# A change to a kernel

A Trainium2 kernel in raw Bass. Each change is traced through the code before it is run; then its result is given, and at the end why.

## The kernel

This version passes the check below. Parts that the changes do not touch are left out, as marked.

~~~python
from contextlib import ExitStack
import concourse.bass as bass
from concourse import mybir
ALU = mybir.AluOpType
ACT = mybir.ActivationFunctionType
F32 = mybir.dt.float32
F32R = mybir.dt.float32r
BF16 = mybir.dt.bfloat16
F8 = mybir.dt.float8e4
AX_X = mybir.AxisListType.X
P = 128
HEADS = 16
LN_EPS = 1e-5
BLOCK = 32
FP6_MAX = 7.5
MX_EPS = 1e-30
TO_E4M3 = 64.0
TIE_DOWN = -(2.0 ** -21) / TO_E4M3
def adaln_block(nc, x, wq, bq, wk, bk, wv, bv, wo, bo, wf, bf, cond, wmod, out):
    B, L, D = x.shape
    NT = L // P
    NC = D // P
    DH = D // HEADS
    HC = HEADS // NC
    INV_SCALE = 1.0 / float(DH) ** 0.5
    NB = D // BLOCK
    MODS = wmod.shape[1] // D
    assert P % DH == 0 and L == 512 and D == 256
    OFFS = [0]
    while 2 * max(OFFS[-1], 1) < L or OFFS[-1] == 0:
        OFFS.append(max(1, 2 * OFFS[-1]))
    NO = len(OFFS)
    assert NO == 10
# ... lines 34 to 39 stand in the diff
    NADD = NO - 1
    LAST_POOL = [3, 4, 5]
# ... lines 42 to 44 left out
    NSPLIT = 3
    NX1 = 3
# ... lines 47 to 50 left out
    with ExitStack() as ctx:
        def sb(name, shape, dt=F32):
            return ctx.enter_context(nc.sbuf_tensor(name, shape, dt))
        def sem(name):
            return ctx.enter_context(nc.semaphore(name))
        ps01, ps23, ps45, ps67 = (ctx.enter_context(nc.psum_tensor(f"ps{i}", [P, 2, 512], F32)) for i in range(4))
        ident = sb("ident", [P, P])
# ... lines 58 to 61 left out
        ones3 = sb("ones3", [NSPLIT, L], BF16)
        w_raw = sb("w_raw", [P, 5, NC, D])
        wT = sb("wT", [P, 5, NC, D])
        bias_rows = sb("bias_rows", [3 * NC, P])
        bias_cols = sb("bias_cols", [P, 3 * NC])
# ... lines 67 to 71 left out
        pv_buf = sb("pv_buf", [P, RING + NRING, NT, D])
# ... lines 73 to 75 left out
        bias_att = sb("bias_att", [NSPLIT, D], BF16)
        bias_ffn = sb("bias_ffn", [NSPLIT, D], BF16)
# ... lines 78 to 84 left out
        dump = sb("dump", [P, NT, D])
# ... lines 86 to 92 left out
        v_mean = sb("v_mean", [P, NC])
        attnT = w_raw[:, 0:2, :, :].rearrange("p a c k -> p (a c k)").rearrange("p (c l) -> p c l", l=L)
        sum1, negmean1, sq1, var1, rstd1, shift1 = (sb(nm, [P, NT]) for nm in
                                                    ("sum1", "negmean1", "sq1", "var1", "rstd1", "shift1"))
        sum2, negmean2, sq2, var2, rstd2, shift2 = (sb(nm, [P, NT]) for nm in
# ... lines 98 to 100 left out
        prod = sb("prod", [P, NO, NC, L])
        score_buf = sb("score_buf", [P, 2 * L])
        s_sb, s2_sb = score_buf[:, 0:L], score_buf[:, L:2 * L]
        d = score_buf[:, 0:NT * NS * HEADS].rearrange("p (t s h) -> p t s h", s=NS, h=HEADS)
# ... lines 105 to 111 stand in the diff
        scores = ps67[:, :, :].rearrange("p k (t c) -> p (k t) c", c=TCOL)[:, :, 0:NS * HEADS].rearrange(
            "p t (s h) -> p t s h", h=HEADS)
        wo_g = sb("wo_g", [P, NC, D])
        wf_g = sb("wf_g", [P, NC, D])
        x_res = sb("x_res", [P, NT, D])
        x1 = sb("x1", [P, NX1, NT, D])
# ... lines 118 to 123 stand in the diff
        xdT = w_raw[:, 2:4, :, :].rearrange("p a c k -> p (a c k)").rearrange("p (c l) -> p c l", l=L)
        outb = sb("outb", [P, NT, D])
        cond_sb, cond_e, cond_r, silu = (h2[0:B, i, :] for i in range(NT))
        brow = zq[0:B, 0:2 * D].rearrange("b (i c) -> b i c", c=D)
        sgn, mag = outb[0:B, 0:2, :], outb[0:B, 2:4, :]
# ... lines 129 to 134 stand in the diff
        s_spill = sem("modulation_spilled")
        s_const = sem("constants_made")
        s_cset = sem("setup_dve_step")
        s_aset = sem("setup_act_step")
        s_pset = sem("setup_pe_step")
        s_wTe = sem("weights_transposed")
# ... lines 141 to 148 left out
        s_xres = sem("x_res_loaded")
        s_out = sem("out_stored")
# ... lines 151 to 154 left out
        s_ln2 = sem("layer_norm2_act_step")
        s_ln2d = sem("layer_norm2_dve_step")
        s_var2 = sem("layer_norm2_variance_ready")
        s_rs2 = sem("layer_norm2_pool_step")
# ... lines 159 to 166 stand in the diff
        s_hcen = sem("centred_h_ready")
        s_vp = sem("v_in_psum")
# ... lines 169 to 172 left out
        s_prod = sem("qk_products_ready")
# ... lines 174 to 179 left out
        s_d = sem("scores_less_max")
        s_e = sem("exps_ready")
        s_w = sem("weights_normalised")
# ... lines 183 to 186 left out
        s_vm = sem("v_mean_ready")
        s_attp = sem("attention_in_psum")
# ... lines 189 to 194 stand in the diff
        s_x1n = sem("x1_norm_ready")
        s_mod = sem("x1_norm_scaled")
        s_h2 = sem("h2_ready")
        s_z = sem("zq_ready")
        s_q8 = sem("q8_ready")
# ... lines 200 to 214 stand in the diff
        TAIL = LAST - 3
        def has(i):
            return 0 <= i < B
        def upto(i):
            return min(max(i, 0), B)
        def by_token(ps):
            return ps[:, :, :].rearrange("p k (t c) -> p (k t) c", c=D)
        def over(small, n):
            return small.unsqueeze(2).broadcast_to([small.shape[0], small.shape[1], n])
# ... lines 224 to 240 left out
        def _(sp):
# ... lines 242 to 275 left out
            def load_row_ga(b):
                if b > 0:
                    sp.wait_ge(s_wog, b)
# ... lines 279 to 292 stand in the diff
                sp.dma_start(tokens(v_dram.ap()[b % 2, P:]), v_base[:, b % 2, :, :]).then_inc(s_vout, 16)
                sp.wait_ge(s_vout, 16 * b + 16)
            def shift_v(b, n):
                i = SHIFTED.index(n)
                if b > 0:
                    sp.wait_ge(s_pv, NO * (b - 1) + n + 1)
                first = P - OFFS[n]
                sp.dma_start(v_shift[:, i, :, :],
                             tokens(v_dram.ap()[b % 2, first:first + L])).then_inc(s_shift[i], 16)
            def store(b):
                sp.wait_ge(s_outb, 2 * b + 2)
                sp.dma_start(tokens(out[b]), outb[:, :, :]).then_inc(s_out, 16)
            def store_last(half_):
                sp.wait_ge(s_outb, 2 * LAST + half_ + 1)
# ... lines 307 to 375 left out
        def _(pool):
# ... lines 377 to 402 left out
            nc.gpsimd.tensor_tensor(fold[:, :].rearrange("p (i h) -> p i h", h=HEADS), first, second,
                                    ALU.add).then_inc(s_const, 1)
            def split_gated_biases():
                pool.wait_ge(s_cset, SETUP_ROWS)
                nc.gpsimd.tensor_copy(split8[:, 0], gated8[:, :, :]).then_inc(s_split, 1)
                pool.wait_ge(s_split, 1)
                nc.gpsimd.tensor_tensor(rest8[:, :, :], gated8[:, :, :], split8[:, 0], ALU.subtract).then_inc(s_split, 1)
# ... lines 410 to 412 left out
                nc.gpsimd.tensor_tensor(rest8[:, :, :], rest8[:, :, :], split8[:, 1], ALU.subtract).then_inc(s_split, 1)
                pool.wait_ge(s_split, 4)
                nc.gpsimd.tensor_copy(split8[:, 2], rest8[:, :, :]).then_inc(s_split, 1)
            def gate_projection(b):
                pool.wait_ge(s_rowga, 16 * b + 16)
# ... lines 418 to 424 stand in the diff
                pool.wait_ge(s_rowgb, 16 * b + 16)
                if b == 0:
                    pool.wait_ge(s_wTe, 5)
                else:
                    pool.wait_ge(s_ffp, 2 * b)
                nc.gpsimd.tensor_tensor(wf_g[:, :, :], wT[:, 4, :, :],
                                        row_gb[:, :, :].broadcast_to([P, NC, D]), ALU.mult).then_inc(s_wfg, 1)
            def rstd_before(b):
# ... lines 433 to 436 left out
                pool.wait_ge(s_rs1, NRS1 * b + 1)
                nc.gpsimd.tensor_tensor(shift1[:, :], negmean1[:, :], rstd1[:, :], ALU.mult).then_inc(s_rs1, 1)
# ... lines 439 to 443 left out
            def add(b, n):
                t = tiles_of(n)
                pool.wait_ge(s_pv, NO * b + n + 1)
                if n > 1:
                    pool.wait_ge(s_add, NADD * b + n - 1)
                dst = pv_buf[:, b % 2, t:NT, :]
                nc.gpsimd.tensor_tensor(dst, dst, ring(b, n)[:, t:NT, :], ALU.add).then_inc(s_add, 1)
            def add_last(n):
                pool.wait_ge(s_pv, NO * LAST + n + 1)
# ... lines 453 to 455 left out
                nc.gpsimd.tensor_tensor(dst, dst, ring(LAST, n), ALU.add).then_inc(s_add, 1)
            for b in STEPS:
# ... lines 458 to 461 left out
                if has(b - 3):
                    gate_ffn(b - 3)
                if has(b):
                    add(b, 1)
# ... lines 466 to 477 stand in the diff
                    add(b, 7)
                    add(b, 8)
                    add(b, 9)
# ... lines 481 to 493 left out
        def _(pe):
# ... lines 495 to 507 left out
            def weight_transposes(i):
# ... lines 509 to 516 left out
                for k in range(NC):
                    for c in range(NC):
                        mm = nc.tensor.transpose(ps[:, k, P * c:P * c + P], w_raw[:, i, c, P * k:P * k + P],
                                                 ident[:, :])
                mm.then_inc(s_pset, 1)
            weight_transposes(1)
            weight_transposes(0)
            pe.wait_ge(s_cset, 5)
            for j in range(2 * NC):
                mm = nc.tensor.transpose(ps23[:, 1, B * j:B * j + B], mod[:, j // NC, P * (j % NC):P * (j % NC) + P],
                                         ident[0:B, 0:B])
            pe.wait_ge(s_small, 48)
            mm = nc.tensor.transpose(ps23[:, 1, 64:64 + 3 * NC], bias_rows[:, :], ident[0:3 * NC, 0:3 * NC])
            mm.then_inc(s_pset, 1)
            def other_modulation():
                pe.wait_ge(s_wmod[1], 16)
                pe.wait_ge(s_wTe, 2)
# ... lines 534 to 539 stand in the diff
                if b == 0:
                    pe.wait_ge(s_cset, SETUP_COLS)
                else:
                    pe.wait_ge(s_v, NC * b - c)
                for t in range(NT):
                    mm = nc.tensor.transpose(ps23[:, c, P * t:P * t + P], x_norm[:, t, P * c:P * c + P], ident[:, :])
                mm.then_inc(s_hTp, 1)
            def k_rows(b, j):
                if j == 1:
                    pe.wait_ge(s_hT, NC * (b + 1))
                    if b == 0:
                        pe.wait_ge(s_wTe, 1)
                    if b == 1:
                        pe.wait_ge(s_s, 2)
                for k in range(NC):
                    mm = nc.tensor.matmul(ps23[:, j, :], wT[:, 1, k, P * j:P * j + P], hT[:, k, :],
                                          start=(k == 0), stop=(k == NC - 1))
                mm.then_inc(s_kp, 1)
# ... lines 558 to 571 stand in the diff
                    pe.wait_ge(s_wTe, 3)
                    pe.wait_ge(s_k, NC)
# ... lines 574 to 576 left out
                for k2 in (1, 0):
                    for t in (2 * k2, 2 * k2 + 1):
                        col = TILE[t][1]
                        for k in range(NC):
                            mm = nc.tensor.matmul(ps23[:, k2, col:col + D], h_cen[:, k, P * t:P * t + P],
# ... lines 582 to 610 stand in the diff
                if which == 0:
                    if b == 0:
                        pe.wait_ge(s_const, CONST_ALL)
# ... lines 614 to 617 left out
                if which < 2:
                    for c in range(NC):
                        for g, n in enumerate(SETS[which]):
                            mm = nc.tensor.matmul(ps23[32 * g:32 * g + 32, 1, :], sel_sum[:, which, c, :],
                                                  prod[:, n, c, :], start=(c == 0 and which == 0),
                                                  stop=(c == NC - 1 and which == 1), skip_group_check=True)
                else:
# ... lines 625 to 629 left out
                    for c in range(NC):
                        for i, n in enumerate(SETS[which]):
                            g = 2 * c + i
                            mm = nc.tensor.matmul(ps23[32 * g:32 * g + 32, 0, :], sel_sum[:, 0, c, :],
                                                  prod[:, n, c, :], start=True, stop=True, skip_group_check=True)
                if which:
# ... lines 636 to 651 stand in the diff
                for t in range(NT):
                    col = TCOL * (t % 2) + P
                    mm = nc.tensor.matmul(ps67[:, t // 2, col:col + 2 * HEADS], s2_sb[:, P * t:P * t + P], fold[:, :],
                                          start=True, stop=True, skip_group_check=True)
# ... lines 656 to 677 stand in the diff
                    pe.wait_ge(s_prod, NO * B)
                    pe.wait_ge(s_xdT, b)
                for t in range(NT):
                    for c in range(NC):
                        mm = nc.tensor.transpose(ps[:, c, P * t:P * t + P], xd[:, t, P * c:P * c + P], ident[:, :])
                mm.then_inc(s_xdTp, 1)
            def ffn(b, half_):
                ps = ps67 if b < TAIL else ps23
# ... lines 686 to 704 stand in the diff
                if pre:
# ... lines 706 to 727 stand in the diff
                    weight_transposes(4)
                if pre:
                    head_sums(b + 1, 0)
                if post:
                    ffn(b - 3, 0)
                    ffn(b - 3, 1)
# ... lines 734 to 745 stand in the diff
            ffn(LAST - 3, 1)
            v_means(LAST)
            xd_transposes(LAST - 2)
# ... lines 749 to 759 left out
        def _(act):
# ... lines 761 to 774 left out
            def sums_before(b):
# ... lines 776 to 778 left out
                ins.then_inc(s_ln1, 1)
            def squares_before(b):
                act.wait_ge(s_ln1, NLN1 * (b - 1) + 1)
                act.wait_ge(s_rs1, NRS1 * b)
                nc.scalar.activation(negmean1[:, :], sum1[:, :], ACT.Copy, scale=-1.0 / D).then_inc(s_ln1, 1)
                act.wait_ge(s_ln1, NLN1 * (b - 1) + 2)
                for t in range(NT):
                    ins = nc.scalar.activation(dump[:, t, :], x_in[:, t, :], ACT.Square, bias=negmean1[:, t:t + 1],
                                               accum_out=sq1[:, t:t + 1])
                ins.then_inc(s_ln1, 1)
                act.wait_ge(s_ln1, NLN1 * (b - 1) + 3)
                nc.scalar.activation(var1[:, :], sq1[:, :], ACT.Copy, scale=1.0 / D, bias=LN_EPS).then_inc(s_var1, 1)
            def norm_before(b):
                act.wait_ge(s_rs1, NRS1 * (b + 1))
# ... lines 793 to 815 stand in the diff
                if b > 0:
                    act.wait_ge(s_h2, b)
                norm(x1[:, b % NX1], x1_norm, rstd2, shift2, s_x1n)
            def h_modulated(b, c):
                act.wait_ge(s_hTp, NC * (b + 1) - c)
                if b == 0:
                    act.wait_ge(s_cset, SETUP_COLS)
# ... lines 823 to 828 left out
                nc.scalar.activation(hT[:, c, :], ps23[:, c, :], ACT.Identity, scale=mod_cols[:, NC + c:NC + c + 1],
                                     bias=mod_cols[:, c:c + 1],
                                     accum_out=h_sum[:, b % 4, c:c + 1]).then_inc(s_hT, 1)
            def centre_h(b):
# ... lines 833 to 836 left out
                nc.scalar.activation(h_off[:, :], h_sum[:, b % 4, :], ACT.Copy, scale=-1.0 / L).then_inc(s_hoff, 1)
                act.wait_ge(s_hoff, b + 1)
# ... lines 839 to 849 stand in the diff
                    act.wait_ge(s_prod, NO * (b - 1))
                nc.scalar.activation(kT[:, b % 2, j, :], ps23[:, j, :], ACT.Identity,
                                     bias=bias_cols[:, j:j + 1]).then_inc(s_k, 1)
            def evacuate_v(b):
                if b > 1:
                    act.wait_ge(s_pv, NO * (b - 1))
                for i, k2 in enumerate((1, 0)):
                    act.wait_ge(s_vp, NC * b + i + 1)
                    nc.scalar.activation(v_base[:, b % 2, 2 * k2:2 * k2 + 2, :],
                                         ps23[:, k2, :].rearrange("p (t c) -> p t c", c=D), ACT.Copy).then_inc(s_v, 1)
# ... lines 860 to 878 stand in the diff
                    act.wait_ge(s_ffp, 2 * b)
                ps = ps67 if b < TAIL else ps01
# ... lines 881 to 886 stand in the diff
                if b > 0:
                    act.wait_ge(s_xd, b)
                nc.scalar.activation(q8[:, :], zq[:, :], ACT.Identity, bias=tie[:, 0:1],
                                     saturate=False).then_inc(s_q8, 1)
# ... lines 891 to 900 stand in the diff
            h_modulated(0, 1)
            h_modulated(0, 0)
# ... lines 903 to 909 stand in the diff
            norm_before(1)
# ... lines 911 to 915 left out
            squares_before(2)
            evacuate_weight(3)
            for b in range(-1, LAST):
                main, ahead, norm1 = has(b), has(b + 2) and b >= 0, has(b + 3) and b >= 0
                if has(b - 3):
# ... lines 921 to 971 stand in the diff
            evacuate_xd(LAST - 2)
            mean_of_v(LAST)
# ... lines 974 to 980 left out
        def _(dve):
            def chain(s, per, b):
                k = [0]
                def link(ins):
                    k[0] += 1
                    ins.then_inc(s, 1)
                    dve.wait_ge(s, per * b + k[0])
                return link, k
            def variance(src, negmean, var, step, done):
# ... lines 990 to 1000 left out
                nc.vector.tensor_tensor(var[:, :], var[:, :], diff2[:, :], ALU.add).then_inc(done, 1)
                assert k[0] == NLN2D
            link, k = chain(s_cset, 0, 0)
# ... lines 1004 to 1011 left out
            link(nc.vector.tensor_copy(mod_flat[:, 0:2 * D], ps45[0:B, 0, :]))
            link(nc.vector.tensor_scalar(mod[:, 1, :], mod[:, 1, :], 1.0, None, ALU.add))
            dve.wait_ge(s_pset, 5)
# ... lines 1015 to 1020 stand in the diff
                dve.wait_ge(s_pset, 7)
                link(nc.vector.tensor_copy(mod_flat[:, 2 * D:], ps67[0:B, :, :].rearrange("b k n -> b (k n)")))
                assert k[0] == SETUP_MOD
                for i, m in enumerate((2, 5)):
                    nc.vector.tensor_scalar(sgn[:, i, :], mod[:, m, :], 0.0, 2.0, ALU.is_ge, ALU.mult)
# ... lines 1026 to 1035 left out
            def setup_ffn_weight():
                link, k = chain(s_cset, 0, 0)
                k[0] = SETUP_ROWS
                dve.wait_ge(s_w_in[4], 16)
                dve.wait_ge(s_const, 3)
# ... lines 1041 to 1045 left out
                link(nc.vector.reciprocal(wf_inv[:, :], wf_scale[:, :]))
                link(nc.vector.tensor_tensor(wf_b, wf_b, over(wf_inv[:, :], BLOCK), ALU.mult))
                link(nc.vector.tensor_scalar(wf_q[:, :], w_raw[:, 4, :, :].rearrange("p c k -> p (c k)"), TIE_DOWN,
                                             None, ALU.add, saturate=False))
                link(nc.vector.tensor_tensor(wf_b, wf_qb, over(wf_scale[:, :], BLOCK), ALU.mult))
# ... lines 1051 to 1057 stand in the diff
                o = OFFS[n]
# ... lines 1059 to 1065 stand in the diff
                link, k = chain(s_post, NPOST, b)
# ... lines 1067 to 1075 stand in the diff
                if b > 0:
                    dve.wait_ge(s_xdTp, b)
                nc.vector.tensor_tensor(zq[:, :].rearrange("p (g k) -> p g k", k=BLOCK),
                                        h2[:, :, :].rearrange("p t (g k) -> p (t g) k", k=BLOCK),
                                        over(mx_inv, BLOCK), ALU.mult).then_inc(s_z, 1)
            def dequantise(b):
# ... lines 1082 to 1095 stand in the diff
                dve.wait_ge(s_T, b + 1)
                if b == 0:
                    dve.wait_ge(s_wTe, 4)
                else:
                    dve.wait_ge(s_pv, NO * b)
# ... lines 1101 to 1124 stand in the diff
                if n == 0:
                    dve.wait_ge(s_w, b + 1)
# ... lines 1127 to 1162 left out
            def merge_last():
# ... lines 1164 to 1166 left out
                nc.vector.tensor_tensor(dst, dst, pv_buf[:, 1 - LAST % 2], ALU.add).then_inc(s_addl, 1)
            for b in STEPS:
                main, pre = has(b), has(b + 1)
                def qk(*ns):
                    if pre:
                        for n in ns:
                            qk_product(b + 1, n)
                def pv(n):
                    if main:
# ... lines 1176 to 1187 stand in the diff
                pv(2)
                qk(1)
                pv(3)
                qk(2)
                qk(3)
                if has(b - 2):
# ... lines 1194 to 1212 stand in the diff
                if has(b - 2):
                    quantise(b - 2)
# ... lines 1215 to 1222 stand in the diff
            pv_product(LAST, 3)
            add_last(1)
            pv_product(LAST, 4)
# ... lines 1226 to 1232 stand in the diff
            dequantise(LAST - 2)
            add_last(7)
            result(LAST - 3, 0)
# ... lines 1236 to 1244 left out
            dve.wait_ge(s_x1, B)
# ... lines 1246 to 1274 left out
~~~

## The check

Each version is built for the chip and then run in the instruction-level simulator with its race detector on. The run must end, and the outputs must be finite and agree with the reference within bounds. A version can fail by a data race, a semaphore race, a deadlock, NaN or inf, wrong values, a read of memory that it has not written, or a refusal by the build. The simulator fills memory that was never written with NaN and refuses most reads of bytes that still belong to an earlier tile.

## Change 1, to the kernel above

~~~diff
--- before.py
+++ after.py
@@ -34,6 +34,7 @@
     SLOT = [2 * (n % 4) + n // 4 for n in range(8)] + [8, 9]
     NS = 10
     TCOL = L // 2
+    VM = L - NC
     SETS = [[0, 1, 2, 3], [4, 5, 6, 7], [8, 9]]
     SHIFTED = [n for n in range(NO) if 0 < OFFS[n] < P]
     RING, NRING = 2, 4
@@ -105,7 +106,7 @@
         by_t = ps45[:, :, :].rearrange("p k (t c) -> p (k t) c", c=TCOL)
         w = by_t[:, :, 0:NS * HEADS].rearrange("p t (s h) -> p t s h", h=HEADS)
         mx, z_sum = (by_t[:, :, (NS + i) * HEADS:(NS + i + 1) * HEADS] for i in range(2))
-        amax, mx_inv, mx_scale = (by_t[:, i, (NS + 2) * HEADS:(NS + 2) * HEADS + NT * NB] for i in range(3))
+        amax, mx_inv = (by_t[:, i, (NS + 2) * HEADS:(NS + 2) * HEADS + NT * NB] for i in range(2))
         mx0 = sb("mx0", [P, NT, HEADS])
         em = sb("em", [P, NT, HEADS])
         z_inv = sb("z_inv", [P, NT, HEADS])
@@ -118,6 +119,7 @@
         rows8 = x1[0:B, NX1 - 1, :, :]
         x1_norm = sb("x1_norm", [P, NT, D])
         h2 = sb("h2", [P, NT, D])
+        mx_scale = sb("mx_scale", [P, NT * NB])
         zq = sb("zq", [P, NT * D])
         q8 = sb("q8", [P, NT * D], F8)
         xd = zq[:, :].rearrange("p (t c) -> p t c", c=D)
@@ -129,6 +131,8 @@
         gated8, rest8 = h2[0:B, 0:2, :], h2[0:B, 2:4, :]
         s_cond = sem("condition_loaded")
         s_small = sem("small_loaded")
+        s_qopen = sem("q_banks_opened")
+        s_qseed = sem("q_bias_in_psum")
         s_brow = sem("bias_rows_loaded")
         s_w_in = [sem(f"{nm}_loaded") for nm in ("wq", "wk", "wv", "wo", "wf")]
         s_wmod = [sem(f"wmod_{nm}_loaded") for nm in ("columns", "rows")]
@@ -159,8 +163,7 @@
         s_xnorm = sem("x_norm_ready")
         s_hTp = sem("hT_in_psum")
         s_hT = sem("hT_ready")
-        s_qp = sem("q_in_psum")
-        s_q = sem("q_ready")
+        s_q = sem("q_in_psum")
         s_kp = sem("k_in_psum")
         s_k = sem("k_ready")
         s_hoff = sem("h_mean_ready")
@@ -189,6 +192,7 @@
         s_att = sem("attention_ready")
         s_wog = sem("wo_gated")
         s_wfg = sem("wf_gated")
+        s_yseed = sem("x_in_projection_banks")
         s_yp = sem("y_in_psum")
         s_x1 = sem("x1_ready")
         s_post = sem("post_dve_step")
@@ -200,15 +204,16 @@
         s_xd = sem("xd_ready")
         s_xdTp = sem("xdT_in_psum")
         s_xdT = sem("xdT_ready")
+        s_fseed = sem("x1_in_ffn_banks")
         s_ffp = sem("ffn_in_psum")
         s_outb = sem("out_ready")
         CONST_SUM = 6 + 4 * NC
         CONST_ALL = CONST_SUM + NO + 1
         SETUP_COLS, SETUP_MOD, SETUP_ROWS, SETUP_WF = 6, 7, 14, 20
         NGATED = 5
-        NLN1, NRS1, NLN2, NLN2D, NRS2 = 3, 2, 3, 3, 2
+        NLN1, NRS1, NLN2, NLN2D, NRS2 = 3, 2, 2, 3, 2
         NPOST = 3
-        NSM = 6
+        NSM = 5
         TILE = [(t // 2, (t % 2) * D) for t in range(NT)]
         LAST = B - 1
         STEPS = range(-3, LAST)
@@ -279,14 +284,14 @@
                 sp.dma_start(row_ga[:, :, :], rows_dram.ap()[b, GA:GA + 1].partition_broadcast(P)).then_inc(s_rowga, 16)
             def load_bias_att(b):
                 if b > 0:
-                    sp.wait_ge(s_yp, b)
+                    sp.wait_ge(s_yp, 2 * b)
                 sp.dma_start(bias_att[:, :], bias_dram.ap()[b, :, 0]).then_inc(s_batt, 16)
             def load_bias_ffn(b):
                 if b > 0:
                     sp.wait_ge(s_ffp, 2 * b)
                 sp.dma_start(bias_ffn[:, :], bias_dram.ap()[b, :, 1]).then_inc(s_bffn, 16)
             def load_x_res(b):
-                sp.wait_ge(s_x1, b)
+                sp.wait_ge(s_yseed, 2 * b)
                 sp.dma_start(x_res[:, :, :], tokens(x[b])).then_inc(s_xres, 16)
             def spill_v(b):
                 sp.wait_ge(s_v, NC * (b + 1))
@@ -418,7 +423,7 @@
                 if b == 0:
                     pool.wait_ge(s_wTe, 4)
                 else:
-                    pool.wait_ge(s_yp, b)
+                    pool.wait_ge(s_yp, 2 * b)
                 nc.gpsimd.tensor_tensor(wo_g[:, :, :], wT[:, 3, :, :],
                                         row_ga[:, :, :].broadcast_to([P, NC, D]), ALU.mult).then_inc(s_wog, 1)
             def gate_ffn(b):
@@ -466,12 +471,12 @@
                     add(b, 2)
                     add(b, 3)
                     add(b, 4)
+                if has(b):
+                    gate_projection(b)
+                    add(b, 5)
+                    add(b, 6)
                 if has(b + 3):
                     rstd_before(b + 3)
-                if has(b):
-                    add(b, 5)
-                    gate_projection(b)
-                    add(b, 6)
                 if has(b - 1):
                     rstd_after(b - 1)
                 if has(b):
@@ -534,6 +539,11 @@
                 modulation(ps67[0:B, 0, :], 1)
                 modulation(ps67[0:B, 1, :], 2).then_inc(s_pset, 1)
             weight_transposes(2)
+            pe.wait_ge(s_wTe, 2)
+            pe.wait_ge(s_const, 6)
+            for j in range(NC):
+                mm = nc.tensor.matmul(ps01[:, j, :], ones3[:, 0:P], ones3[:, :], start=True, stop=True)
+            mm.then_inc(s_qopen, 1)
             def h_transposes(b, c):
                 if c == 1:
                     pe.wait_ge(s_xnorm, b + 1)
@@ -558,14 +568,13 @@
             def q_rows(b):
                 if b == 0:
                     pe.wait_ge(s_wTe, 2)
-                else:
-                    pe.wait_ge(s_prod, NO * b)
                 pe.wait_ge(s_hT, NC * (b + 1))
                 for j in range(NC):
+                    pe.wait_ge(s_qseed, NC * b + j + 1)
                     for k in range(NC):
                         mm = nc.tensor.matmul(ps01[:, j, :], wT[:, 0, k, P * j:P * j + P], hT[:, k, :],
-                                              start=(k == 0), stop=(k == NC - 1))
-                    mm.then_inc(s_qp, 1)
+                                              start=False, stop=(k == NC - 1), skip_group_check=True)
+                mm.then_inc(s_q, 1)
             def v_rows(b):
                 pe.wait_ge(s_hcen, b + 1)
                 if b == 0:
@@ -582,29 +591,39 @@
                                                   wT[:, 2, k, :], start=(t % 2 == 0 and k == 0),
                                                   stop=(t % 2 == 1 and k == NC - 1), skip_group_check=True)
                     mm.then_inc(s_vp, 1)
+            def x_free(b):
+                if b == 0:
+                    pe.wait_ge(s_cset, SETUP_MOD)
+                else:
+                    pe.wait_ge(s_d, b)
+                if b == 2:
+                    pe.wait_ge(s_wTe, 5)
+                if has(b - 2):
+                    pe.wait_ge(s_x1, b - 1)
+                if has(b - 4):
+                    pe.wait_ge(s_outb, 2 * (b - 3))
             def v_means(b):
                 pe.wait_ge(s_hT, NC * (b + 1))
                 if b == LAST:
                     pe.wait_ge(s_x1, LAST)
                 else:
-                    pe.wait_ge(s_d, 2 * b + 4)
+                    x_free(b + 1)
                 for c in range(NC):
                     for k in range(NC):
-                        mm = nc.tensor.matmul(ps67[:, 0, c:c + 1], wT[:, 2, k, P * c:P * c + P],
+                        mm = nc.tensor.matmul(ps67[:, 1, VM + c:VM + c + 1], wT[:, 2, k, P * c:P * c + P],
                                               h_sum[:, b % 4, k:k + 1], start=(k == 0), stop=(k == NC - 1))
                 mm.then_inc(s_vmp, 1)
             def attention_transposes(b):
                 pe.wait_ge(s_vm, b + 1)
-                if has(b - 2) and b < LAST - 1:
-                    pe.wait_ge(s_xdT, b - 1)
                 if b == LAST:
                     pe.wait_ge(s_addl, len(LAST_DVE) + 1)
                 else:
                     pe.wait_ge(s_add, NADD * (b + 1))
                 for t in range(NT):
                     for c in range(NC):
-                        mm = nc.tensor.transpose(ps67[:, c, P * t:P * t + P], pv_buf[:, b % 2, t, P * c:P * c + P],
-                                                 ident[:, :])
+                        mm = nc.tensor.matmul(ps67[:, c, P * t:P * t + P], pv_buf[:, b % 2, t, P * c:P * c + P],
+                                              ident[:, :], start=(t == 0), stop=(t == NT - 1), is_transpose=True,
+                                              skip_group_check=True)
                 mm.then_inc(s_attp, 1)
             def head_sums(b, which):
                 pe.wait_ge(s_prod, NO * b + max(SETS[which]) + 1)
@@ -636,16 +655,7 @@
                     mm.then_inc(s_sp, 1)
             def scores_by_token(b):
                 pe.wait_ge(s_s, 2 * b + 2)
-                if b == 0:
-                    pe.wait_ge(s_cset, SETUP_MOD)
-                else:
-                    pe.wait_ge(s_d, 2 * b)
-                if b == 2:
-                    pe.wait_ge(s_wTe, 5)
-                if has(b - 2):
-                    pe.wait_ge(s_x1, b - 1)
-                if has(b - 4):
-                    pe.wait_ge(s_outb, 2 * (b - 3))
+                x_free(b)
                 for t in range(NT):
                     col = TCOL * (t % 2)
                     nc.tensor.transpose(ps67[:, t // 2, col:col + P], s_sb[:, P * t:P * t + P], ident[:, :])
@@ -656,22 +666,27 @@
                 mm.then_inc(s_T, 1)
             def project(b):
                 pe.wait_ge(s_batt, 16 * b + 16)
-                pe.wait_ge(s_att, b + 1)
+                pe.wait_ge(s_att, NC * (b + 1))
                 for k2 in range(2):
+                    if b < LAST:
+                        pe.wait_ge(s_yseed, 2 * b + k2 + 1)
                     nc.tensor.matmul(ps67[:, k2, :].rearrange("p (t c) -> p t c", c=D), ones3[:, 0:P],
-                                     bias_att[:, :].unsqueeze(1).broadcast_to([NSPLIT, 2, D]), start=True, stop=False)
-                pe.wait_ge(s_wog, b + 1)
-                for t in range(NT):
-                    k2, col = TILE[t]
-                    for k in range(NC):
-                        mm = nc.tensor.matmul(ps67[:, k2, col:col + D], attnT[:, k, P * t:P * t + P],
-                                              wo_g[:, k, :], start=False, stop=(t % 2 == 1 and k == NC - 1))
-                mm.then_inc(s_yp, 1)
+                                     bias_att[:, :].unsqueeze(1).broadcast_to([NSPLIT, 2, D]), start=(b == LAST),
+                                     stop=False, skip_group_check=True)
+                    if k2 == 0:
+                        pe.wait_ge(s_wog, b + 1)
+                    for t in (2 * k2, 2 * k2 + 1):
+                        col = TILE[t][1]
+                        for k in range(NC):
+                            mm = nc.tensor.matmul(ps67[:, k2, col:col + D], attnT[:, k, P * t:P * t + P],
+                                                  wo_g[:, k, :], start=False, stop=(t % 2 == 1 and k == NC - 1),
+                                                  skip_group_check=True)
+                    mm.then_inc(s_yp, 1)
             def xd_transposes(b):
                 pe.wait_ge(s_xd, b + 1)
                 if b < TAIL:
                     ps = ps67
-                    pe.wait_ge(s_d, 2 * b + 8)
+                    pe.wait_ge(s_d, b + 4)
                     pe.wait_ge(s_vm, b + 3)
                 else:
                     ps = ps01
@@ -686,19 +701,20 @@
                 if half_ == 0:
                     pe.wait_ge(s_bffn, 16 * b + 16)
                     pe.wait_ge(s_xdT, b + 1)
-                    if b < TAIL:
-                        pe.wait_ge(s_x1, b + 3)
-                    else:
+                    if b >= TAIL:
                         pe.wait_ge(s_s, 2 * B)
                         pe.wait_ge(s_outb, 2 * b)
+                if b < TAIL:
+                    pe.wait_ge(s_fseed, 2 * b + half_ + 1)
                 nc.tensor.matmul(ps[:, half_, :].rearrange("p (t c) -> p t c", c=D), ones3[:, 0:P],
-                                 bias_ffn[:, :].unsqueeze(1).broadcast_to([NSPLIT, 2, D]), start=True, stop=False)
+                                 bias_ffn[:, :].unsqueeze(1).broadcast_to([NSPLIT, 2, D]), start=(b >= TAIL), stop=False,
+                                 skip_group_check=True)
                 pe.wait_ge(s_wfg, b + 1)
                 for t in (2 * half_, 2 * half_ + 1):
                     col = TILE[t][1]
                     for k in range(NC):
                         mm = nc.tensor.matmul(ps[:, half_, col:col + D], xdT[:, k, P * t:P * t + P], wf_g[:, k, :],
-                                              start=False, stop=(t % 2 == 1 and k == NC - 1))
+                                              start=False, stop=(t % 2 == 1 and k == NC - 1), skip_group_check=True)
                 mm.then_inc(s_ffp, 1)
             for b in STEPS:
                 main, pre, ahead, post = has(b), has(b + 1), has(b + 2), has(b - 3)
@@ -706,22 +722,20 @@
                     q_rows(b + 1)
                 if b == -1:
                     other_modulation()
+                if post:
+                    xd_transposes(b - 3)
                 if pre:
                     v_rows(b + 1)
                 if has(b - 1):
-                    v_means(b - 1)
-                if post:
-                    xd_transposes(b - 3)
+                    attention_transposes(b - 1)
                 if ahead:
                     h_transposes(b + 2, 1)
                     h_transposes(b + 2, 0)
                 if has(b - 1):
-                    attention_transposes(b - 1)
+                    project(b - 1)
                 if ahead and b != -1:
                     k_rows(b + 2, 1)
                     k_rows(b + 2, 0)
-                if has(b - 1):
-                    project(b - 1)
                 if b == -1:
                     weight_transposes(3)
                 if b == 1:
@@ -734,12 +748,14 @@
                 if pre:
                     head_sums(b + 1, 1)
                     head_sums(b + 1, 2)
+                if main:
+                    v_means(b)
+                if pre:
                     scores_by_token(b + 1)
                 if b == -1:
                     k_rows(1, 1)
                     k_rows(1, 0)
             xd_transposes(LAST - 3)
-            v_means(LAST - 1)
             attention_transposes(LAST - 1)
             project(LAST - 1)
             ffn(LAST - 3, 0)
@@ -793,23 +809,26 @@
                 if b > 0:
                     act.wait_ge(s_hTp, b)
                 norm(x_in, x_norm, rstd1, shift1, s_xnorm)
-            def sums_after(b):
+            def take_x1(b):
+                if b >= NX1:
+                    act.wait_ge(s_outb, 2 * (b - NX1 + 1))
+                for t in range(NT):
+                    if t % 2 == 0:
+                        act.wait_ge(s_yp, 2 * b + t // 2 + 1)
+                    ins = nc.scalar.activation(x1[:, b % NX1, t, :], by_token(ps67)[:, t, :], ACT.Identity,
+                                               accum_out=sum2[:, t:t + 1])
+                ins.then_inc(s_x1, 1)
+            def squares_after(b):
                 act.wait_ge(s_x1, b + 1)
-                for t in range(NT):
-                    ins = nc.scalar.activation(dump[:, t, :], x1[:, b % NX1, t, :], ACT.Identity,
-                                               accum_out=sum2[:, t:t + 1])
-                ins.then_inc(s_ln2, 1)
-            def squares_after(b):
-                act.wait_ge(s_ln2, NLN2 * b + 1)
                 if b > 0:
                     act.wait_ge(s_rs2, NRS2 * b)
                 nc.scalar.activation(negmean2[:, :], sum2[:, :], ACT.Copy, scale=-1.0 / D).then_inc(s_ln2, 1)
-                act.wait_ge(s_ln2, NLN2 * b + 2)
+                act.wait_ge(s_ln2, NLN2 * b + 1)
                 for t in range(NT):
                     ins = nc.scalar.activation(dump[:, t, :], x1[:, b % NX1, t, :], ACT.Square,
                                                bias=negmean2[:, t:t + 1], accum_out=sq2[:, t:t + 1])
                 ins.then_inc(s_ln2, 1)
-                act.wait_ge(s_ln2, NLN2 * b + 3)
+                act.wait_ge(s_ln2, NLN2 * b + 2)
                 nc.scalar.activation(var2[:, :], sq2[:, :], ACT.Copy, scale=1.0 / D, bias=LN_EPS).then_inc(s_var2, 1)
             def norm_after(b):
                 act.wait_ge(s_rs2, NRS2 * (b + 1))
@@ -839,11 +858,11 @@
                 for c in range(NC):
                     ins = nc.scalar.activation(h_cen[:, c, :], hT[:, c, :], ACT.Identity, bias=h_off[:, c:c + 1])
                 ins.then_inc(s_hcen, 1)
-            def add_q_bias(b):
+            def seed_q(b):
+                act.wait_ge(s_prod, NO * b)
                 for j in range(NC):
-                    act.wait_ge(s_qp, NC * b + j + 1)
-                    nc.scalar.activation(ps01[:, j, :], ps01[:, j, :], ACT.Identity,
-                                         bias=bias_cols[:, 2 * NC + j:2 * NC + j + 1]).then_inc(s_q, 1)
+                    nc.scalar.activation(ps01[:, j, :], bias_cols[:, 2 * NC + j:2 * NC + j + 1].broadcast_to([P, L]),
+                                         ACT.Copy).then_inc(s_qseed, 1)
             def evacuate_k(b, j):
                 act.wait_ge(s_kp, NC * (b + 1) - j)
                 if b > 1:
@@ -860,19 +879,25 @@
             def mean_of_v(b):
                 act.wait_ge(s_vmp, b + 1)
                 if b > 0:
-                    act.wait_ge(s_att, b)
+                    act.wait_ge(s_att, NC * b)
                 for c in range(NC):
-                    ins = nc.scalar.activation(v_mean[:, c:c + 1], ps67[:, 0, c:c + 1], ACT.Identity, scale=1.0 / L,
-                                               bias=bias_cols[:, NC + c:NC + c + 1])
+                    ins = nc.scalar.activation(v_mean[:, c:c + 1], ps67[:, 1, VM + c:VM + c + 1], ACT.Identity,
+                                               scale=1.0 / L, bias=bias_cols[:, NC + c:NC + c + 1])
                 ins.then_inc(s_vm, 1)
             def evacuate_attention(b):
                 act.wait_ge(s_vm, b + 1)
                 act.wait_ge(s_attp, b + 1)
                 if b > 0:
-                    act.wait_ge(s_yp, b)
+                    act.wait_ge(s_yp, 2 * b)
                 for c in range(NC):
-                    ins = nc.scalar.activation(attnT[:, c, :], ps67[:, c, :], ACT.Identity, bias=v_mean[:, c:c + 1])
-                ins.then_inc(s_att, 1)
+                    nc.scalar.activation(attnT[:, c, :], ps67[:, c, :], ACT.Identity,
+                                         bias=v_mean[:, c:c + 1]).then_inc(s_att, 1)
+            def seed_projection(b):
+                act.wait_ge(s_xres, 16 * b + 16)
+                for k2 in range(2):
+                    act.wait_ge(s_att, NC * b + k2 + 1)
+                    nc.scalar.activation(ps67[:, k2, :].rearrange("p (t c) -> p t c", c=D),
+                                         x_res[:, 2 * k2:2 * k2 + 2, :], ACT.Copy).then_inc(s_yseed, 1)
             def evacuate_xd(b):
                 act.wait_ge(s_xdTp, b + 1)
                 if b > 0:
@@ -881,6 +906,17 @@
                 for c in range(NC):
                     ins = nc.scalar.activation(xdT[:, c, :], ps[:, c, :], ACT.Copy)
                 ins.then_inc(s_xdT, 1)
+            def seed_ffn(b):
+                act.wait_ge(s_x1, b + 3)
+                for k2 in range(2):
+                    nc.scalar.activation(ps67[:, k2, :].rearrange("p (t c) -> p t c", c=D),
+                                         x1[:, b % NX1, 2 * k2:2 * k2 + 2, :], ACT.Copy).then_inc(s_fseed, 1)
+            def take_result(b, half_):
+                act.wait_ge(s_ffp, 2 * b + half_ + 1)
+                if b > 0 and half_ == 0:
+                    act.wait_ge(s_out, 16 * b)
+                nc.scalar.activation(outb[:, 2 * half_:2 * half_ + 2, :],
+                                     ps67[:, half_, :].rearrange("p (t c) -> p t c", c=D), ACT.Copy).then_inc(s_outb, 1)
             def quantised(b):
                 act.wait_ge(s_const, 3)
                 act.wait_ge(s_z, b + 1)
@@ -891,10 +927,8 @@
             def exps(b):
                 act.wait_ge(s_max, b + 1)
                 nc.scalar.activation(em[:, :, :], mx0[:, :, :], ACT.Exp, scale=-INV_SCALE).then_inc(s_em, 1)
-                for k2 in range(2):
-                    t = slice(2 * k2, 2 * k2 + 2)
-                    act.wait_ge(s_d, 2 * b + k2 + 1)
-                    nc.scalar.activation(w[:, t], d[:, t], ACT.Exp, scale=INV_SCALE).then_inc(s_e, 1)
+                act.wait_ge(s_d, b + 1)
+                nc.scalar.activation(w, d[:, :, :, :], ACT.Exp, scale=INV_SCALE).then_inc(s_e, 1)
             norm_before(0)
             evacuate_weight(1)
             evacuate_weight(0)
@@ -903,7 +937,6 @@
             evacuate_weight(2)
             evacuate_k(0, 1)
             evacuate_k(0, 0)
-            add_q_bias(0)
             centre_h(0)
             sums_before(1)
             squares_before(1)
@@ -921,51 +954,60 @@
                     quantised(b - 3)
                 if main:
                     exps(b)
+                if has(b - 1):
+                    mean_of_v(b - 1)
                 if b == 0:
                     evacuate_k(1, 1)
                     evacuate_k(1, 0)
-                if main:
-                    add_q_bias(b + 1)
                 if ahead:
                     norm_before(b + 2)
+                if has(b - 3):
+                    evacuate_xd(b - 3)
                 if main:
                     evacuate_v(b + 1)
                 if has(b - 1):
-                    mean_of_v(b - 1)
-                if has(b - 3):
-                    evacuate_xd(b - 3)
-                if has(b - 1):
                     evacuate_attention(b - 1)
+                    seed_projection(b - 1)
                 if ahead:
                     h_modulated(b + 2, 1)
                     h_modulated(b + 2, 0)
                 if norm1:
                     sums_before(b + 3)
-                    squares_before(b + 3)
+                if has(b - 1):
+                    take_x1(b - 1)
                 if ahead:
                     evacuate_k(b + 2, 1)
                     evacuate_k(b + 2, 0)
+                if has(b - 3):
+                    seed_ffn(b - 3)
+                if ahead:
                     centre_h(b + 2)
-                if has(b - 1):
-                    sums_after(b - 1)
+                if norm1:
+                    squares_before(b + 3)
                 if b == 1:
                     evacuate_weight(4)
                 if has(b - 1):
                     squares_after(b - 1)
+                if has(b - 3):
+                    take_result(b - 3, 0)
+                    take_result(b - 3, 1)
                 act.wait_ge(s_sp, 2 * (b + 1) + 1)
                 if b >= 0:
                     act.wait_ge(s_T, b + 1)
                 nc.scalar.activation(s_sb[:, :], ps23[:, 1, :], ACT.Copy).then_inc(s_s, 1)
                 act.wait_ge(s_sp, 2 * (b + 1) + 2)
                 nc.scalar.activation(s2_sb[:, :], ps23[:, 0, :], ACT.Copy).then_inc(s_s, 1)
+                if has(b + 2):
+                    seed_q(b + 2)
                 if has(b - 1):
                     norm_after(b - 1)
             quantised(LAST - 3)
             exps(LAST)
+            mean_of_v(LAST - 1)
             evacuate_xd(LAST - 3)
-            mean_of_v(LAST - 1)
             evacuate_attention(LAST - 1)
-            sums_after(LAST - 1)
+            seed_projection(LAST - 1)
+            take_x1(LAST - 1)
             squares_after(LAST - 1)
             quantised(LAST - 2)
             norm_after(LAST - 1)
@@ -1015,6 +1057,10 @@
             nc.vector.tensor_copy(bias_cols[:, :], ps23[:, 1, 64:64 + 3 * NC])
             link(nc.vector.tensor_copy(cols8[:, :, :], ps23[:, 1, 0:2 * NC * B].rearrange("p (j b) -> p b j", b=B)))
             assert k[0] == SETUP_COLS
+            dve.wait_ge(s_qopen, 1)
+            for j in range(NC):
+                nc.vector.tensor_copy(ps01[:, j, :],
+                                      bias_cols[:, 2 * NC + j:2 * NC + j + 1].broadcast_to([P, L])).then_inc(s_qseed, 1)
             def setup_rows():
                 link, k = chain(s_cset, 0, 0)
                 k[0] = SETUP_COLS
@@ -1051,7 +1097,7 @@
                 assert k[0] == SETUP_WF
             def qk_product(b, n):
                 if n == 0:
-                    dve.wait_ge(s_q, NC * (b + 1))
+                    dve.wait_ge(s_q, b + 1)
                     dve.wait_ge(s_k, NC * (b + 1))
                     if b > 0:
                         dve.wait_ge(s_sp, 2 * b)
@@ -1059,7 +1105,7 @@
                 nc.vector.tensor_tensor(prod[:, n, :, o:L], ps01[:, :, o:L], kT[:, b % 2, :, 0:L - o],
                                         ALU.mult).then_inc(s_prod, 1)
             def residual(b):
-                dve.wait_ge(s_yp, b + 1)
+                dve.wait_ge(s_yp, 2 * b + 2)
                 dve.wait_ge(s_xres, 16 * b + 16)
                 nc.vector.tensor_tensor(x1[:, b % NX1], by_token(ps67), x_res[:, :, :], ALU.add).then_inc(s_x1, 1)
             def block_maxima(b):
@@ -1067,9 +1113,9 @@
                 dve.wait_ge(s_h2, b + 1)
                 link(nc.vector.tensor_reduce(amax, h2[:, :, :].rearrange("p t (g k) -> p (t g) k", k=BLOCK), AX_X,
                                              ALU.max, apply_absolute_value=True))
-                link(nc.vector.tensor_scalar(mx_scale, amax, TO_E4M3 / FP6_MAX, TO_E4M3 * MX_EPS,
+                link(nc.vector.tensor_scalar(mx_scale[:, :], amax, TO_E4M3 / FP6_MAX, TO_E4M3 * MX_EPS,
                                              ALU.mult, ALU.max))
-                nc.vector.reciprocal(mx_inv, mx_scale).then_inc(s_post, 1)
+                nc.vector.reciprocal(mx_inv, mx_scale[:, :]).then_inc(s_post, 1)
                 assert k[0] == NPOST - 1
             def quantise(b):
                 dve.wait_ge(s_post, NPOST * b + NPOST)
@@ -1082,14 +1128,13 @@
                 dve.wait_ge(s_q8, b + 1)
                 nc.vector.tensor_tensor(xd[:, :, :].rearrange("p t (g k) -> p (t g) k", k=BLOCK),
                                         q8[:, :].rearrange("p (g k) -> p g k", k=BLOCK),
-                                        over(mx_scale, BLOCK), ALU.mult).then_inc(s_xd, 1)
+                                        over(mx_scale[:, :], BLOCK), ALU.mult).then_inc(s_xd, 1)
             def result(b, half_):
                 dve.wait_ge(s_ffp, 2 * b + half_ + 1)
                 if b > 0 and half_ == 0:
                     dve.wait_ge(s_out, 16 * b)
                 t = slice(2 * half_, 2 * half_ + 2)
-                ps = ps67 if b < TAIL else ps23
-                nc.vector.tensor_tensor(outb[:, t, :], ps[:, half_, :].rearrange("p (t c) -> p t c", c=D),
+                nc.vector.tensor_tensor(outb[:, t, :], ps23[:, half_, :].rearrange("p (t c) -> p t c", c=D),
                                         x1[:, b % NX1, t, :], ALU.add).then_inc(s_outb, 1)
             def softmax_max(b):
                 link, k = chain(s_sm, NSM, b)
@@ -1101,24 +1146,20 @@
                 link(nc.vector.tensor_reduce(mx, scores.rearrange("p t s h -> p t h s"), AX_X, ALU.max))
                 nc.vector.tensor_scalar(mx0[:, :, :], mx, 0.0, None, ALU.max).then_inc(s_max, 1)
                 dve.wait_ge(s_max, b + 1)
-                for k2 in range(2):
-                    t = slice(2 * k2, 2 * k2 + 2)
-                    nc.vector.tensor_tensor(d[:, t], scores[:, t], per_head(mx0[:, t], NS), ALU.subtract).then_inc(s_d, 1)
+                nc.vector.tensor_tensor(d[:, :, :, :], scores, per_head(mx0, NS), ALU.subtract).then_inc(s_d, 1)
             def per_head(v, n):
-                return v.unsqueeze(2).broadcast_to([P, v.shape[1], n, HEADS])
+                return v[:, :, :].unsqueeze(2).broadcast_to([P, NT, n, HEADS])
             def softmax_weights(b):
                 link, k = chain(s_sm, NSM, b)
                 k[0] = 1
                 dve.wait_ge(s_em, b + 1)
-                for k2 in range(2):
-                    t = slice(2 * k2, 2 * k2 + 2)
-                    dve.wait_ge(s_e, 2 * b + k2 + 1)
-                    link(nc.vector.tensor_tensor(w[:, t], w[:, t], per_head(em[:, t], NS), ALU.subtract))
+                dve.wait_ge(s_e, b + 1)
+                link(nc.vector.tensor_tensor(w, w, per_head(em, NS), ALU.subtract))
                 link(nc.vector.tensor_reduce(z_sum, w.rearrange("p t s h -> p t h s"), AX_X, ALU.add))
                 link(nc.vector.scalar_tensor_tensor(out=z_sum, in0=em[:, :, :], scalar=float(L), in1=z_sum,
                                                     op0=ALU.mult, op1=ALU.add))
                 link(nc.vector.reciprocal(z_inv[:, :, :], z_sum))
-                nc.vector.tensor_tensor(w, w, per_head(z_inv[:, :, :], NS), ALU.mult).then_inc(s_w, 1)
+                nc.vector.tensor_tensor(w, w, per_head(z_inv, NS), ALU.mult).then_inc(s_w, 1)
                 assert k[0] == NSM
             def pv_product(b, n):
                 t = tiles_of(n)
@@ -1176,12 +1217,12 @@
                         pv_product(b, n)
                 if main:
                     softmax_max(b)
+                if has(b - 3):
+                    dequantise(b - 3)
                 if b == 1:
                     setup_ffn_weight()
                 if main:
                     softmax_weights(b)
-                if has(b - 3):
-                    dequantise(b - 3)
                 pv(0)
                 pv(1)
                 qk(0)
@@ -1194,19 +1235,13 @@
                     block_maxima(b - 2)
                 pv(4)
                 qk(4)
-                if has(b - 1):
-                    residual(b - 1)
                 qk(5)
                 pv(5)
                 qk(6)
                 qk(7)
                 pv(6)
-                if has(b - 3):
-                    result(b - 3, 0)
                 qk(8)
                 qk(9)
-                if has(b - 3):
-                    result(b - 3, 1)
                 pv(7)
                 pv(8)
                 pv(9)
@@ -1215,8 +1250,8 @@
                 if b == -1:
                     setup_rows()
             softmax_max(LAST)
+            dequantise(LAST - 3)
             softmax_weights(LAST)
-            dequantise(LAST - 3)
             pv_product(LAST, 0)
             pv_product(LAST, 1)
             pv_product(LAST, 2)
@@ -1226,7 +1261,6 @@
             block_maxima(LAST - 2)
             quantise(LAST - 2)
             pv_product(LAST, 5)
-            residual(LAST - 1)
             pv_product(LAST, 6)
             add_last(6)
             pv_product(LAST, 7)
~~~

### Trace

1. The diff in order.
   - `VM = L - NC` = 510 names a column pair of a PSUM bank.
   - `mx_scale` moves from ps45 to a 32-float SBUF tile.
   - `s_qp` is dropped. `s_qopen`, `s_qseed`, `s_yseed` and `s_fseed` are added. NLN2 becomes 2 and NSM becomes 5.
   - `s_yp` counts 2 per batch, and `load_x_res` waits on `s_yseed`.
   - Pool: `gate_projection` moves up and `rstd_before` moves down.
   - PE: ps01 is opened with `start=True`, and q, projection and ffn accumulate with `start=False` onto seeds. `x_free` is factored out. `v_means` moves to ps67 bank 1. `attention_transposes` loses its `s_xdT` wait and uses start flags. Step order changes.
   - ACT: `take_x1`, `seed_q`, `seed_projection`, `seed_ffn` and `take_result` are added. `s_att` counts 2 per batch, and `exps` is one piece.
   - DVE: first q seed, one `s_d` per batch, `dequantise` moved up, and residuals removed except the last.

2. Do the q seeds accumulate? The opening matmuls write 128 partitions by 512 columns of both ps01 banks with `start=True`, so all bits are set. DVE copies the bias after `s_qopen`, and `q_rows(0)` waits `s_qseed` 1 then 2. Later seeds come from ACT, after `s_prod` reaches 10·b. The Trainium skill's PSUM page says engine writes leave `has_written` alone, and `start=False` adds where the bit is set. ps01 meets a printed `start=True` again only in the tail `xd_transposes`, behind `s_prod >= NO * B`. The bank used by `weight_transposes(2)` is left out. The old `q_rows(0)` wrote ps01 after waiting only for `s_wTe` 2, so bank sharing there is not indicated.

3. Projection seeds. `attention_transposes` starts each bank at t=0, clearing it, then t=1..3 overwrite clear columns and set bits. All 512 columns end set, as an fp32 transpose does set its bits by the same skill page. `evacuate_attention` increments `s_att` once per bank. `seed_projection` waits for NC·b+1 and NC·b+2, then writes x, and `project` waits `s_yseed` per bank. The sum is x + bias + product; for LAST, `start=True` keeps the DVE residual. Closed by `pe.wait_ge(s_yseed, 2 * b + k2 + 1)`.

4. FFN seeds at step b: bits are set over both banks by `project(b-1)`. `seed_ffn(b-3)` follows `take_x1(b-1)` and waits `s_x1 >= b`. `ffn` waits `s_fseed`. `take_result` waits `s_ffp` per half, and ps67 is released by the `s_outb` wait in `x_free`. That orders correctly.

5. `v_means(b)` clears bank 1's bits and writes columns 510 and 511. Is the bank free? `x_free(b+1)` waits `s_d >= b+1`, `s_x1 >= b` and `s_outb >= 2(b-2)`. Scores use at most column 256+160=416. ACT reads the means after `exps(b+1)`, which waits `s_d >= b+2`, so the DVE score reads are over. No collision there.

6. The removed wait: `if has(b - 2) and b < LAST-1: pe.wait_ge(s_xdT, b - 1)`. What now orders the attention transposes behind the xd evacuation? At step b=3 PE issues `q_rows(4)`, `xd_transposes(0)`, `v_rows(4)`, `attention_transposes(2)`. For `b < TAIL`, `xd_transposes(0)` writes ps67 banks 0 and 1. ACT at that step runs `exps(3)`, `mean_of_v(2)`, `norm_before(5)`, `evacuate_xd(0)`, `evacuate_v(4)`, `evacuate_attention(2)`. `evacuate_xd(0)` reads ps67 banks 0 and 1.

7. Waits of `attention_transposes(2)`: `s_vm >= 3` and `s_add >= 27`. The third `s_vm` increment is `mean_of_v(2)`, which precedes `evacuate_xd(0)` on ACT. It was already required by `xd_transposes(0)` itself (`s_vm, b + 3` = 3). `s_add` 27 is the end of Pool's adds for batch 2, fed by step-2 products. Neither follows `evacuate_xd(0)`.

8. Could `v_rows(4)` between them close it? It waits `s_hcen >= 5`, made by `centre_h(4)` in ACT step 2. Three of its lines are left out, but they are unchanged. In the old order `v_rows(b+1)` ran on PE before `xd_transposes(b-3)`, so a wait there for `s_xdT` of batch b-3 would have hung the passing version. ACT's old order also put `evacuate_v(b+1)`, which needs `v_rows(b+1)`, before `evacuate_xd(b-3)`. No wait in it can therefore imply this evacuation. PE reaches no `s_v` wait before the attention transposes either: `h_transposes` now comes after them.

9. So the ACT read of ps67 (`xdT[:, c, :]` from `ps[:, c, :]`) and the PE write of the same banks by `attention_transposes(b-1)` are unordered. ACT starts only once `s_xdTp` lands, while PE has just eight matmuls of `v_rows` per half between. The overlap is likely in time too. It needs has(b-3) inside the loop with B above 4. B is not printed; names such as `cols8` and the explicit `has(b - 4)` guards indicate enough batches. In the tail, `xd_transposes(LAST-3)` uses ps01 and is not affected.

10. Deadlock check at step b: `project(b-1)` needs the ACT seeds, issued before `h_modulated(b+2)` and needing only attention. `gate_projection(b)` needs `s_yp >= 2b`, from `project(b-1)`, which needs only `s_wog >= b` from the previous step. `rstd_before(b+3)` feeds ACT's next step. `take_x1(b-1)` waits `s_outb >= 2(b-3)`, met by the previous step's `take_result`. No cycle is visible.

11. Remaining places: `s_d`, `s_e` and NSM=5 agree (1 + one subtraction + reduce + scalar op + reciprocal = 5). NLN2=2 matches its two increments. `mx_scale` in SBUF has its write chained before `reciprocal`. Seeds are fp32 writes into PSUM by ACT and DVE, which are legal.

12. Weighing: the accumulation flags and seeds hold together. The removed `s_xdT` wait leaves a write-after-read on ps67 that no printed line orders, on every step with a post batch. The race detector should report it before any value comparison. The residual doubt is the unseen batch count and left-out lines.

Verdict before the run: it fails with a data race (chance of passing: 10 in 100).

### Result

The version failed with a data race.

~~~text
PsumBankConflict: PSUM bank conflict (core 0): Activation READ(ps3) and the earlier PE WRITE(ps3) both use PSUM bank 6, partitions 0-31, and nothing orders them: the earlier instruction is PE instruction #326 and engine Activation is only synchronized with PE instructions through #315.
Prior Instruction I-1202 :  PE Matmult out=[dt.float32@ps3_set+128:[[1024, 128], [1, 128]]] in=[dt.float32@ident_set:[[128, 128], [1, 128]], dt.float32@pv_buf_set+256:[[6144, 128], [1, 128]]] start_tensor_calc=False stop_tensor_calc=False is_transpose=True tile_size=(128, 128) tile_position=(0, 0) 
Current Instruction I-2205 : ACT Activation wait:S[xdT_in_psum]>=1 out=[dt.float32@w_raw_set+1024:[[2560, 128], [1, 512]]] in=[dt.float32@ps3_set:[[1024, 128], [1, 512]], 0, 1, 0] func=ActivationFunctionType.Copy 
~~~

## Trying a fix

Steps 6 to 9 found it. The Activation instruction waiting on `xdT_in_psum` >= 1 is `evacuate_xd(0)`. PE #326 is `attention_transposes(2)` at c=0, t=1 (ps3+128, pv_buf+256); synchronization reaches only #315. The deleted `s_xdT` wait must return, with its batch guard.

~~~diff
--- before.py
+++ after.py
@@ -616,4 +616,6 @@
             def attention_transposes(b):
                 pe.wait_ge(s_vm, b + 1)
+                if has(b - 2) and b < LAST - 1:
+                    pe.wait_ge(s_xdT, b - 1)
                 if b == LAST:
                     pe.wait_ge(s_addl, len(LAST_DVE) + 1)
~~~

`s_xdT` rises after the second bank has been read, so both ps67 banks are free before the attention transposes write. PE issues `xd_transposes(b - 3)` first, and ACT issues `evacuate_xd(b - 3)` before `evacuate_attention(b - 1)`, so no cycle appears. The guard leaves out the tail, where xd uses ps01. The FFN seeds and `take_result` come later in the same step and may hide another fault, but their printed waits agree. Chance of passing: 88 in 100.

The patched version passed the check.

The pass confirms that the `s_xdT` wait orders the two engines, at B as run; the patched version was not run on a chip. It cures the fault and adds no order beyond what the banks need, except that one increment covers both. It gives up the change's removal of that wait, and with it the unsafe overlap of `evacuate_xd` with `attention_transposes`. The check asked for no other edit.

## Why change 1 failed

Two engines that use one PSUM bank and quadrant must be ordered: the message and the Trainium skill's PSUM page both say so. Before the change the guarded `s_xdT` wait protected these lines. By that page an overlap on a chip raises `PSUM_COLLISION` and mostly returns wrong data to the reader. A write that lands first would also put attention values into `xdT` (not run).

The trace in hindsight. Steps 6 to 8 decided it.

- Step 9 is false in "eight matmuls of `v_rows` per half": 2 tiles by NC = 2 gives four per half, eight in all.
- Step 10 is false in "which needs only `s_wog >= b`": `project` also waits `s_batt`, `s_att` and `s_yseed`. It is false too in "needing only attention": `seed_projection` also waits `s_xres`.
- Step 2's "printed `start=True`" in the tail is not printed: `xd_transposes` calls `nc.tensor.transpose` with no start argument. Its "after waiting only for `s_wTe` 2" is false: the old `q_rows(0)` also waited `s_hT`.

Step 2's bank sharing rested on left-out lines, and step 9's batch count on inputs that are not printed. The message settles that the loop reaches b = 3 with a post batch, so B is at least 5. The patched version's pass settles the seed, flag and deadlock doubts for the simulator only.

To carry over. When a wait on PSUM is deleted or PSUM users are reordered, check that any two accesses to one bank and quadrant by different engines are still ordered, reads and writes alike. A semaphore incremented earlier on the reader's queue does not cover a later read.
